# A change to a kernel

A Trainium2 kernel in raw Bass. Each change is traced through the code before it is run; then its result is given, and at the end why.

## The inputs

From the reference program:

~~~python
kernel_name = 'mk_conv_preact_d2_conv_nchw256_r4_c5e8cd'
~~~

The reference program's inputs, by name, type and shape:

~~~text
x: float32 [32, 64, 28, 28]
L0_conv_w1: float32 [256, 64, 3, 3]
L0_conv_bn1_scale: float32 [256]
L0_conv_bn1_bias: float32 [256]
L0_conv_bn1_mean: float32 [256]
L0_conv_bn1_var: float32 [256]
L0_conv_w2: float32 [256, 64, 3, 3]
L0_conv_bn2_scale: float32 [256]
L0_conv_bn2_bias: float32 [256]
L0_conv_bn2_mean: float32 [256]
L0_conv_bn2_var: float32 [256]
L0_conv_lambdas: float32 [4]
L1_conv_masks: float32 [8, 128, 128]
L1_conv_conv_w: float32 [1, 3, 7, 7]
L1_conv_in_gamma: float32 [64]
L1_conv_in_beta: float32 [64]
~~~

## The kernel

This version passes the check below. Parts that the changes do not touch are left out, as marked.

~~~python
from contextlib import ExitStack
import numpy as np
import concourse.bass as bass
from concourse import mybir
ALU = mybir.AluOpType
ACT = mybir.ActivationFunctionType
AX_X = mybir.AxisListType.X
F32 = mybir.dt.float32
BF16 = mybir.dt.bfloat16
F16 = mybir.dt.float16
P = 128
B, C, H, W = 32, 64, 28, 28
HW = H * W
HALF = HW // 2
RH = H // 2
NT = B // 2
G = 4
PW = W + 2
PAD = (H + 2) * PW
KS = 9
CH = 4
CP = CH * W
NJ = H // CH
MB, MH, MW = 8, 128, 128
KW = 7
NCH = 3
EPS = 1e-5
# ... lines 28 to 36 left out
K_RH = K_JOIN + P
K_FIRST = K_RH + H
K_ID = K_FIRST
# ... lines 40 to 42 left out
K_RW = K_SEL + 64
K_N = K_RW + CH * CP
Q_SCALE, Q_BIAS, Q_MEAN, Q_VAR, Q_LAM, Q_GAMMA, Q_BETA, Q_N = 0, 4, 8, 12, 16, 18, 19, 20
CLEARED = 5
BIG = 1024
LOW = 512 - HALF
AT_GROUP = 496
AT_ATT = 392
def wait(eng, sem, count):
    if count > 0:
        eng.wait_ge(sem, count)
def has(t):
    return 0 <= t < NT
def build(nc, x, w1, w2, par, scale1, masks, band_w, cst, out):
    x_v = x.rearrange("(t i) c h w -> t (i c) (h w)", i=2)
    out_v = out.rearrange("(t i) c h w -> t (i c) (h w)", i=2)
# ... lines 59 to 62 left out
    with ctx:
        def sb(name, shape, dt):
            return ctx.enter_context(nc.sbuf_tensor(name, shape, dt))
        def sem(name):
            return ctx.enter_context(nc.semaphore(name))
        X = sb("X", [P, NT, HW], F32)
        o = sb("o", [P, NT, HW], F32)
        signs = sb("signs", [P, HW], F16)
        E = sb("E", [P, 2, PAD], F16)
        round1 = sb("round1", [P, HW], F32)
        first = sb("first", [P, 2, HW], F16)
        round2 = sb("round2", [P, 2, HW], F16)
        gate0 = sb("gate0", [P, 2, HW], F16)
        S2 = sb("S2", [P, 2, 2, PAD], F16)
        RD = sb("RD", [P, 2, 2, 2, HW], F16)
        acc0 = sb("acc0", [P, 2, HW], F32)
        mask_b = sb("mask_b", [P, 2, HW], F32)
        att_b = sb("att_b", [P, 2, HW], F32)
# ... lines 81 to 86 stand in the diff
        veps = sb("veps", [P, 2, NT], F32)
        nm1 = sb("nm1", [P, NT], F32)
        ve1 = sb("ve1", [P, NT], F32)
        r1 = sb("r1", [P, NT], F32)
# ... lines 91 to 93 left out
        nm2 = sb("nm2", [P, NT], F32)
        ve2 = sb("ve2", [P, NT], F32)
        r2 = sb("r2", [P, NT], F32)
        nmr2 = sb("nmr2", [P, NT], F32)
        ve3 = sb("ve3", [P, NT], F32)
        r3 = sb("r3", [P, NT], F32)
        nsc3 = sb("nsc3", [P, NT], F32)
        sc3 = sb("sc3", [P, NT], F32)
        bi3 = sb("bi3", [P, NT], F32)
# ... lines 103 to 107 left out
        cs = sb("cs", [P, K_N], F32)
# ... lines 109 to 124 left out
        part = sb("part", [P, 3, 2], BF16)
# ... lines 126 to 128 left out
        g5 = sb("g5", [P, 2], F32)
        ng5 = sb("ng5", [P, 1], F32)
        mhalf = sb("mhalf", [P, 8], F32)
# ... lines 132 to 135 left out
        mlo = sb("mlo", [CP, MB, NJ], F32)
        mT = sb("mT", [CP, B, NJ], F32)
        mR = sb("mR", [CP, 2, CP], F32)
        def late(t, n, rows=P):
            return o[0:rows, :, :].rearrange("p t n -> p (t n)")[:, t * HW:t * HW + n]
# ... lines 141 to 147 left out
        big = [ctx.enter_context(nc.psum_tensor(f"big{i}", [P, BIG], F32)) for i in range(3)]
        small = [ctx.enter_context(nc.psum_tensor(f"small{i}", [P, 512], F32)) for i in range(2)]
        SLOT = {"c2_0": 0, "c1_1": 0, "c1_0": 1, "y": 1, "c2_1": 2, "join": 2}
        def sums(name, first_half=0, halves=2):
            at = LOW + HALF * first_half
            return big[SLOT[name]][:, at:at + halves * HALF]
# ... lines 154 to 159 stand in the diff
        w1_in = [sem(f"w1_in{q}") for q in range(2)]
        w2_in, par_in, cst_in, mask_in, band_in = (
            sem(n) for n in ("w2_in", "par_in", "cst_in", "mask_in", "band_in"))
        cst_rest, scale_in, half_ones = sem("cst_rest"), sem("scale_in"), sem("half_ones")
        w1_signs, w1_ready, join_ready = sem("w1_signs"), sem("w1_ready"), sem("join_ready")
        scale_sign = sem("scale_sign")
        w2_signs, w2_sums, w2_flips, w2_ready, col_read = (
            sem(n) for n in ("w2_signs", "w2_sums", "w2_flips", "w2_ready", "col_read"))
        cleared, prep, prep_pow, bn1_ready = sem("cleared"), sem("prep"), sem("prep_pow"), sem("bn1_ready")
        parts_ready, mix_ready, beta_ready, beta_sum = (
            sem(n) for n in ("parts_ready", "mix_ready", "beta_ready", "beta_sum"))
        mask_h, mask_hs, mask_hw, mask_mix, mask_turned, mask_rows = (
            sem(n) for n in ("mask_h", "mask_hs", "mask_hw", "mask_mix", "mask_turned", "mask_rows"))
        mask_stored, half_ready, mix_prep = sem("mask_stored"), sem("half_ready"), sem("mix_prep")
        stats = [sem(f"stats{i}") for i in range(3)]
        local = [sem(f"local{i}") for i in range(3)]
        group1, group2 = sem("group1"), sem("group2")
        mean1, mean2 = sem("mean1"), sem("mean2")
        steps1, steps2 = sem("steps1"), sem("steps2")
        var1, var2 = sem("var1"), sem("var2")
        rstd1, rstd2, shift2 = sem("rstd1"), sem("rstd2"), sem("shift2")
        bias1, shift1, square1 = sem("bias1"), sem("shift1"), sem("square1")
        signed, joined, packed = sem("signed"), sem("joined"), sem("packed")
        conv1_done, rounded1, whole1, parted1 = sem("conv1_done"), sem("rounded1"), sem("whole1"), sem("parted1")
        gated0, gated = sem("gated0"), sem("gated")
        conv2_done, rounded2, whole2, split = sem("conv2_done"), sem("rounded2"), sem("whole2"), sem("split")
        y_done, y_added, block_relu, x1_ready = (
            sem(n) for n in ("y_done", "y_added", "block_relu", "x1_ready"))
        mask_bc = [sem(f"mask_bc{i}") for i in range(2)]
        norm2, u_ready, turned, maxed, pooled, mask_col = (
            sem(n) for n in ("norm2", "u_ready", "turned", "maxed", "pooled", "mask_col"))
        att_done, sigm, att_stored = sem("att_done"), sem("sigm"), sem("att_stored")
        warm_ready, att_spread, picks_ready = sem("warm_ready"), sem("att_spread"), sem("picks_ready")
        att_bc = [sem(f"att_bc{i}") for i in range(2)]
# ... lines 194 to 208 stand in the diff
            def load_x(t):
                if has(t):
                    sp.dma_start(X[:, t, :], x_v[t]).then_inc(x_in[t], 16)
            def load_mask(t):
                if not has(t):
                    return
                wait(sp, u_ready, t - 1)
                for i in range(2):
                    sp.dma_start(mask_b[64 * i:64 * i + 64, t % 2, :],
                                 m_dram[t * 2 + i].partition_broadcast(64)).then_inc(mask_bc[t % 2], 16)
            def store_attention(t):
                if has(t) and t % 2:
                    sp.wait_ge(sigm, t // 2 + 1)
                    sp.dma_start(a_group[t // 2], att_s[:, :]).then_inc(att_stored, 16)
            def load_attention(t):
                if not has(t):
                    return
                sp.wait_ge(att_stored, (t // 2 + 1) * 16)
                wait(sp, o_ready, t - 1)
                for i in range(2):
                    sp.dma_start(att_b[64 * i:64 * i + 64, t % 2, :],
                                 a_dram[t * 2 + i].partition_broadcast(64)).then_inc(att_bc[t % 2], 16)
# ... lines 231 to 240 stand in the diff
                sp.dma_start(w1f[:, q, :], w1[:, q, :]).then_inc(w1_in[q], 16)
            load_x(1)
            sp.dma_start(w2f, w2).then_inc(w2_in, 16)
            sp.dma_start(cs[:, K_FIRST:K_N], cst[:, K_FIRST:K_N]).then_inc(cst_rest, 16)
            sp.dma_start(mfull, masks.rearrange("b h w -> h b w")).then_inc(mask_in, 16)
            load_x(2)
            load_x(3)
            sp.dma_start(band[:, :, :], band_w).then_inc(band_in, 16)
            for t in range(4, NT):
                load_x(t)
            for g in range(2):
                sp.wait_ge(mask_rows, g + 1)
                sp.dma_start(m_dram.rearrange("(g b) (j n) -> g (b j) n", g=2, n=CP)[g], mR[:, g, :])\
                  .then_inc(mask_stored, 16)
            sp.wait_ge(mask_stored, 32)
            load_mask(0)
            for k in range(1, NT):
                load_mask(k)
                store_attention(k - 3)
# ... lines 260 to 272 stand in the diff
                flat = S2[:, :, :, :].rearrange("p a q n -> p (a q) n")
                inside = flat[:, :, 2 * PW - 1:2 * PW + 1]
                sides = bass.AP(inside.tensor, inside.offset, [list(inside.ap[0]), list(inside.ap[1]),
# ... lines 276 to 280 left out
            def mix_scales():
# ... lines 282 to 288 left out
                then(pool.tensor_tensor(alpha[:, :], inv[:, 2:4], prm[:, Q_LAM:Q_LAM + 2], ALU.mult))
                then(pool.tensor_scalar(ng5[:, :], prm[:, Q_GAMMA:Q_GAMMA + 1], -SELECTED, None, ALU.mult))
                then(pool.tensor_scalar(g5[:, :], prm[:, Q_GAMMA:Q_GAMMA + 2], SELECTED, None, ALU.mult))
                then(pool.tensor_tensor(kap[:, :], shf[:, 2:4], prm[:, Q_LAM:Q_LAM + 2], ALU.mult))
                pool.tensor_tensor(kaps[:, :], kap[:, 0:1], kap[:, 1:2], ALU.add).then_inc(beta_sum, 1)
# ... lines 294 to 325 left out
            def make_u(t):
                if has(t):
                    pool.wait_ge(norm2, t + 1)
                    pool.wait_ge(mask_bc[t % 2], (t // 2 + 1) * 32)
                    pool.tensor_tensor(o[:, t, :], o[:, t, :], mask_b[:, t % 2, :], ALU.mult).then_inc(u_ready, 1)
            def mask_column(t):
                if not has(t):
                    return
                wait(pool, att_done, t // 2 - 1)
                pool.tensor_copy(red[:, t // 2 % 2, 2, 1:NJ + 1, 2 * (t % 2):2 * (t % 2) + 2].rearrange("p j b -> p b j"),
                                 mT[:, 2 * t:2 * t + 2, :]).then_inc(mask_col, 1)
            def attend(t):
                if has(t):
                    pool.wait_ge(u_ready, t + 1)
                    pool.wait_ge(att_bc[t % 2], (t // 2 + 1) * 32)
                    pool.tensor_tensor(o[:, t, :], o[:, t, :], att_b[:, t % 2, :], ALU.mult).then_inc(o_ready, 1)
            def add_x(t):
                if has(t):
                    pool.wait_ge(block_relu, t + 1)
                    pool.tensor_tensor(X[:, t, :], X[:, t, :], acc0[:, t % 2, :], ALU.add).then_inc(x1_ready, 1)
            def scale3(t):
                if not has(t):
                    return
                one = slice(t, t + 1)
                pool.wait_ge(local[2], t + 1)
                pool.tensor_scalar(ve3[:, one], mv[:, 2, t, 1:2], EPS, None, ALU.add).then_inc(var3, 1)
                pool.wait_ge(var3, t + 1)
                pool.tensor_tensor(r3[:, one], ve3[:, one], mhalf[:, 0:1], ALU.pow).then_inc(rstd3, 1)
                pool.wait_ge(rstd3, t + 1)
                pool.tensor_tensor(nsc3[:, one], r3[:, one], ng5[:, :], ALU.mult).then_inc(nscale3, 1)
                pool.wait_ge(nscale3, t + 1)
# ... lines 357 to 362 stand in the diff
                    pool.tensor_tensor(o[:, t, :], o[:, t, :], X[:, t, :], ALU.add).then_inc(fin_added, 1)
            pool.memset(mhalf[:, :], -0.5).then_inc(half_ready, 1)
            pool.memset(E[:, :, :], 0.0).then_inc(cleared, 1)
            pool.wait_ge(half_ready, 1)
            pool.wait_ge(prep, 1)
            pool.tensor_tensor(rs[:, :], pv[:, :], mhalf[:, 0:4], ALU.pow).then_inc(prep_pow, 1)
# ... lines 369 to 375 left out
                make_bias1(n)
            pool.wait_ge(cleared, CLEARED)
            pool.wait_ge(mask_mix, 8)
# ... lines 379 to 407 stand in the diff
                if not has(t):
                    return
                act.wait_ge(mean1, batch(t) + 1)
                wait(act, joined, t)
                act.activation(signs[:, :], X[:, t, :], ACT.Sign, bias=nm1[:, t:t + 1]).then_inc(signed, 1)
            def pack_signs(t):
# ... lines 414 to 418 left out
                wait(act, conv1_done, t * 2 - 2)
                act.activation(inside(E[:, t % 2, :]), sums("join").rearrange("p (h w) -> p h w", w=W), ACT.Copy)\
                   .then_inc(packed, 1)
            def round_sums1(t, q):
                act.wait_ge(conv1_done, t * 2 + q + 1)
                wait(act, whole1, t * 2 + q)
                act.activation(round1[:, :], sums(f"c1_{q}"), ACT.Copy, bias=ROUND, scale=1.0 / IMG)\
                   .then_inc(rounded1, 1)
                act.wait_ge(rounded1, t * 2 + q + 1)
                wait(act, parted1, t * 2 + q - 1)
                wait(act, gated0, t * 2 + q - 1)
                act.activation(first[:, q, :], round1[:, :], ACT.Copy, bias=-ROUND).then_inc(whole1, 1)
            def round_sums2(t, hh):
                if not has(t):
                    return
                act.wait_ge(conv2_done, t * 2 + hh + 1)
                wait(act, whole2, t * 2 + hh - 1)
                wait(act, split, t * 2 + hh - 1)
                act.activation(round2[:, hh, :], sums(f"c2_{hh}"), ACT.Copy, bias=BASE - MID).then_inc(rounded2, 1)
            def move_back(t, hh):
                if not has(t):
                    return
                act.wait_ge(rounded2, t * 2 + hh + 1)
                wait(act, y_done, (t - 2) * 2 + hh + 1)
                act.activation(RD[:, t % 2, hh, 0, :], round2[:, hh, :], ACT.Copy, bias=-BASE).then_inc(whole2, 1)
            def relu_block(t):
                if has(t):
                    act.wait_ge(y_added, t + 1)
                    act.wait_ge(bias1, batch(t) + 1)
                    act.activation(acc0[:, t % 2, :], acc0[:, t % 2, :], ACT.Relu, bias=b1[:, t:t + 1])\
                       .then_inc(block_relu, 1)
            def normalise2(t):
                if has(t):
                    act.wait_ge(shift2, t + 1)
                    act.activation(o[:, t, :], X[:, t, :], ACT.Identity, bias=nmr2[:, t:t + 1],
                                   scale=r2[:, t:t + 1]).then_inc(norm2, 1)
            def sigmoid(t):
# ... lines 456 to 466 stand in the diff
                    act.activation(o[:, t, :], o[:, t, :], ACT.Relu, bias=bi3[:, t:t + 1],
                                   scale=sc3[:, t:t + 1]).then_inc(fin_relu, 1)
            def sign_w1(q):
# ... lines 470 to 473 left out
            act.dma_start(cs[:, 0:K_FIRST], cst[:, 0:K_FIRST]).then_inc(cst_in, 16)
            act.dma_start(scale_f, scale1.partition_broadcast(P)).then_inc(scale_in, 16)
            act.wait_ge(half_ready, 1)
            act.activation(idle[:, :], mhalf[:, 0:4], ACT.Sign)
# ... lines 478 to 489 left out
            for k in range(NT):
# ... lines 491 to 496 left out
                move_back(k, 1)
                if has(k + 1):
                    round_sums1(k + 1, 1)
# ... lines 500 to 523 stand in the diff
                    dve.wait_ge(x_in[t], 16)
                    stats_of(t, 0, X[:, t, :])
            def stats_x1(t):
                if has(t):
                    dve.wait_ge(x1_ready, t + 1)
# ... lines 529 to 538 stand in the diff
                dve.tensor_scalar(nm[:, a:z], ps[:, 0, :], -1.0, None, ALU.mult).then_inc(mean, 1)
                dve.tensor_scalar(veps[:, n, a:z], ps[:, 1, :], EPS, None, ALU.add).then_inc(chain, 1)
                dve.tensor_tensor(dm[:, n, a:z], mv[:, n, a:z, 0], ps[:, 0, :], ALU.subtract).then_inc(chain, 1)
                dve.wait_ge(chain, 2 * count)
                if z - a == 1:
                    dve.scalar_tensor_tensor(ve[:, a:z], dm[:, n, a:z], dm[:, n, a:z], veps[:, n, a:z],
                                             ALU.mult, ALU.add).then_inc(var, 1)
                    return
                dve.tensor_tensor(dm2[:, a:z], dm[:, n, a:z], dm[:, n, a:z], ALU.mult).then_inc(square1, 1)
                dve.wait_ge(square1, count - 2)
                dve.tensor_tensor(ve[:, a:z], dm2[:, a:z], veps[:, n, a:z], ALU.add).then_inc(var, 1)
# ... lines 550 to 552 left out
            def terms2(t):
                if has(t):
                    dve.wait_ge(group2, t + 1)
                    group_terms(1, t, t + 1, nm2, ve2, mean2, steps2, t + 1, var2)
            def gates(t, q):
# ... lines 558 to 563 left out
                wait(dve, conv2_done, t * 2 - 2)
                dve.scalar_tensor_tensor(inside(S2[:, t % 2, q, :]),
                                         sums(f"c1_{q}").rearrange("p (h w) -> p h w", w=W), thr[:, q:q + 1],
                                         gate0[:, q, :].rearrange("p (h w) -> p h w", w=W), ALU.is_gt, ALU.add)\
                   .then_inc(gated, 1)
            def split_sums(t, hh):
                if has(t):
                    dve.wait_ge(rounded2, t * 2 + hh + 1)
                    wait(dve, y_done, (t - 2) * 2 + hh + 1)
                    dve.scalar_tensor_tensor(RD[:, t % 2, hh, 1, :], round2[:, hh, :], BASE, sums(f"c2_{hh}"),
                                             ALU.subtract, ALU.subtract).then_inc(split, 1)
            def finish_block(t):
                if has(t):
                    dve.wait_ge(y_done, 2 * t + 2)
                    dve.wait_ge(rstd1, batch(t) + 1)
                    wait(dve, x1_ready, t - 1)
                    dve.scalar_tensor_tensor(acc0[:, t % 2, :], X[:, t, :], r1[:, t:t + 1], sums("y"),
                                             ALU.mult, ALU.add).then_inc(y_added, 1)
            def add_x(t):
                dve.wait_ge(block_relu, t + 1)
# ... lines 584 to 610 stand in the diff
                ins.then_inc(prep, 1)
                dve.wait_ge(prep, n_prep[0])
            def scales():
                dve.wait_ge(prep_pow, 1)
                link(dve.tensor_tensor(inv[:, :], prm[:, Q_SCALE:Q_SCALE + 4], rs[:, :], ALU.mult))
                link(dve.tensor_tensor(mshift[:, :], prm[:, Q_MEAN:Q_MEAN + 4], inv[:, :], ALU.mult))
                dve.tensor_tensor(shf[:, :], prm[:, Q_BIAS:Q_BIAS + 4], mshift[:, :], ALU.subtract)\
                   .then_inc(bn1_ready, 1)
            def thresholds():
                dve.wait_ge(bn1_ready, 1)
                link(dve.scalar_tensor_tensor(near[:, :], inv[:, 0:2], -1.0, inv[:, 0:2], ALU.mult, ALU.max))
                link(dve.tensor_scalar(ainv[:, :], near[:, :], 1e-30, None, ALU.max))
                link(dve.reciprocal(near[:, :], ainv[:, :]))
                link(dve.scalar_tensor_tensor(at_near[:, :], shf[:, 0:2], -1.0, near[:, :], ALU.mult, ALU.mult))
                link(dve.tensor_scalar(near[:, :], at_near[:, :], REACH, -REACH, ALU.min, ALU.max))
                link(dve.tensor_scalar(near[:, :], near[:, :], ROUND, ROUND, ALU.add, ALU.subtract))
                link(dve.tensor_tensor(at_near[:, :], near[:, :], ainv[:, :], ALU.mult))
# ... lines 628 to 655 left out
            def mask_work():
                dve.wait_ge(mask_hw, 1)
                ps = small[1][0:CP, 0:MB * NJ].rearrange("p (b j) -> p b j", j=NJ)
# ... lines 659 to 664 left out
                for r in range(n_r):
                    at = (r + 0.5) / n_r - 0.5
                    lo = 0 if at < 0 else 1
# ... lines 668 to 671 left out
                    dve.scalar_tensor_tensor(m_v[:, :, r, :], mhw[:, lo + 1:lo + 1 + MB, :], hi_w, mlo[:, :, :],
                                             ALU.mult, ALU.add).then_inc(mask_mix, 1)
                    dve.wait_ge(mask_mix, 2 * r + 2)
            def keep_mask_rows():
                dve.wait_ge(mask_turned, 1)
                for g in range(2):
                    dve.tensor_copy(mR[:, g, :], small[0][0:CP, CP * g:CP * (g + 1)]).then_inc(mask_rows, 1)
# ... lines 679 to 684 left out
            dve.tensor_scalar(pv[:, :], prm[:, Q_VAR:Q_VAR + 4], EPS, None, ALU.add).then_inc(prep, 1)
# ... lines 686 to 690 left out
            dve.tensor_copy(join_w[:, :], cs[:, K_JOIN:K_JOIN + P]).then_inc(join_ready, 1)
# ... lines 692 to 697 left out
            flip_columns()
            dve.wait_ge(cleared, CLEARED)
            gates(0, 0)
            keep_mask_h()
# ... lines 702 to 709 stand in the diff
                if k in BATCH_STEP:
                    terms1(BATCH_STEP[k])
                stats_x1(k - 1)
# ... lines 713 to 718 stand in the diff
                    mask_work()
                if has(k + 1):
                    gates(k + 1, 1)
                if k == 0:
                    keep_beta()
                    keep_mask_rows()
                finish_block(k)
                reduce_chunks(k - 2, 1)
# ... lines 727 to 750 stand in the diff
                a, z = BATCHES[n]
                pe.wait_ge(local[0], z)
                wait(pe, var1, n)
                if n >= 3:
                    wait(pe, pooled, 3 * (a - 4))
                pe.matmul(group_at(0, z - a), cs[:, K_PAIR:K_PAIR + P],
                          mv[:, 0, a:z, :].rearrange("p t m -> p (t m)"), start=True, stop=True).then_inc(group1, 1)
            def group_2(t):
                if not has(t):
                    return
                pe.wait_ge(local[1], t + 1)
                wait(pe, pooled, 3 * t - 4)
                wait(pe, sigm, (t - 1) // 2)
                pe.matmul(group_at(1), cs[:, K_PAIR:K_PAIR + P], mv[:, 1, t, :], start=True, stop=True)\
                  .then_inc(group2, 1)
            def join(t):
# ... lines 767 to 769 left out
                wait(pe, split if t > 1 else packed, 2 * t - 2 if t > 1 else t)
                for hh in range(2):
                    mm = pe.matmul(sums("join", hh, 1), join_w[:, :], signs[:, HALF * hh:HALF * (hh + 1)],
                                   start=True, stop=True)
                mm.then_inc(joined, 1)
            def window(row0, dy, dx, src):
                at = (row0 + dy) * PW + dx
                return bass.AP(src.tensor, src.offset + at, [list(src.ap[0]), [PW, RH], [1, W]])
            def conv1(t, q):
# ... lines 779 to 784 left out
                for s in range(KS):
                    for hh in range(2):
                        mm = pe.matmul(acc[:, LOW + HALF * hh:LOW + HALF * (hh + 1)],
# ... lines 788 to 791 left out
            def conv2(t, hh):
                pe.wait_ge(gated, 2 * t + 2)
                if hh == 1 and has(t + 1):
                    pe.wait_ge(packed, t + 2)
                acc = big[SLOT[f"c2_{hh}"]]
                for s in range(9):
                    for r in range(2):
                        for q in range(2):
                            mm = pe.matmul(acc[64 * q:64 * q + 64, LOW + HALF * r:LOW + HALF * (r + 1)],
                                           w2t[64 * r:64 * r + 64, s, 64 * q:64 * q + 64],
                                           window(RH * hh, s // 3, s % 3, S2[64 * r:64 * r + 64, t % 2, q, :]),
                                           start=(s == 0), stop=(s == 8))
                mm.then_inc(conv2_done, 1)
            def mix(t, hh):
                if not has(t):
                    return
                pe.wait_ge(split, 2 * t + hh + 1)
                if has(t + 1):
                    pe.wait_ge(gated, 2 * t + 3)
                pe.wait_ge(whole2, 2 * t + hh + 1)
                if t == 0 and hh == 0:
                    pe.wait_ge(mix_ready, 12)
                at = LOW + HALF * hh
                for m in range(6):
                    r, n = m // 3, m % 3
                    for i in range(2):
                        mm = pe.matmul(big[SLOT["y"]][64 * i:64 * i + 64, at:at + HALF], wa[:, i, r, n, :],
                                       RD[:, t % 2, hh, i, HALF * r:HALF * (r + 1)],
                                       start=(m == 0), stop=(m == 5))
                mm.then_inc(y_done, 1)
            def turn(t, n):
                if not has(t):
                    return
# ... lines 825 to 840 stand in the diff
                    return
                pe.wait_ge(pooled, t * 3 + 3)
                pe.wait_ge(mask_col, t + 1)
                if t == 1:
# ... lines 845 to 851 stand in the diff
                mm.then_inc(att_done, 1)
            def keep_clock(n, bank):
                for _ in range(n):
                    pe.matmul(bank[:, LOW:512], warm[:, 0:P], warm[:, :], start=True, stop=True)
            def spread_attention(t):
# ... lines 857 to 871 stand in the diff
                for b in range(MB):
                    mm = pe.matmul(small[0][:, b * H:(b + 1) * H], mfull[:, b, :], cs[:, K_RH:K_RH + H],
                                   start=True, stop=True)
                mm.then_inc(mask_h, 1)
            def resize_mask_w():
# ... lines 877 to 879 left out
                for k in range(CH):
                    mm = pe.matmul(small[1][0:CP, 0:MB * NJ], cs[:, K_RW + CP * k:K_RW + CP * (k + 1)],
                                   mh[:, :, k:H:CH], start=(k == 0), stop=(k == CH - 1))
                mm.then_inc(mask_hw, 1)
            def turn_mask():
                pe.wait_ge(mask_mix, 8)
                pe.wait_ge(mask_hs, 1)
                for g in range(2):
                    mm = pe.matmul(small[0][0:CP, CP * g:CP * (g + 1)],
                                   mT[:, 16 * g:16 * g + 16, :].rearrange("p b j -> p (b j)"),
                                   cs[0:CP, K_ID:K_ID + CP], start=True, stop=True)
                mm.then_inc(mask_turned, 1)
            def sum_weights(across):
# ... lines 893 to 896 left out
                for s in range(9):
                    if across:
                        mm = pe.matmul(small[1][:, 0:2], w2s[:, s, :], half_w[:, 0:P:64],
                                       start=(s == 0), stop=(s == 8))
                    else:
                        mm = pe.matmul(small[0][:, 0:P], half_w[:, :], w2s[:, s, :],
                                       start=(s == 0), stop=(s == 8))
                mm.then_inc(w2_sums, 1)
# ... lines 905 to 911 left out
            keep_clock(14, big[0])
            pe.wait_ge(cst_in, 16)
            group_1(0)
            keep_clock(4, big[0])
            pe.wait_ge(join_ready, 1)
            join(0)
            keep_clock(6, big[0])
# ... lines 919 to 924 left out
            sum_weights(True)
            join(1)
            resize_mask()
# ... lines 928 to 934 stand in the diff
                if has(k + 1):
                    conv1(k + 1, 0)
                if k == 0:
                    group_1(2)
                attention(k - 3)
                turn(k - 2, 0)
                conv2(k, 1)
# ... lines 942 to 945 left out
                group_2(k - 1)
# ... lines 947 to 950 left out
                    turn_mask()
                for hh in range(2):
                    mix(k, hh)
# ... lines 954 to 971 stand in the diff
    f = np.float32
    inv = f(1.0) / f(n_out / n_in)
    kernel = max(inv, f(1.0))
    at = (np.arange(n_out, dtype=f) + f(0.5)) * inv - f(0.5)
    w = np.maximum(f(0), f(1) - np.abs(at[None, :] - np.arange(n_in, dtype=f)[:, None]) / kernel)
    return (w / w.sum(axis=0, keepdims=True)).astype(f)
def constants():
    cst = np.zeros((P, K_N), np.float32)
    cst[:, K_ID:K_ID + P] = np.eye(P)
# ... lines 981 to 1001 left out
    for at, one, two in ((Q_SCALE, L0_conv_bn1_scale, L0_conv_bn2_scale), (Q_BIAS, L0_conv_bn1_bias, L0_conv_bn2_bias),
                         (Q_MEAN, L0_conv_bn1_mean, L0_conv_bn2_mean), (Q_VAR, L0_conv_bn1_var, L0_conv_bn2_var)):
# ... lines 1004 to 1031 left out
~~~

## The check

Each version is built for the chip and then run in the instruction-level simulator with its race detector on. The run must end, and the outputs must be finite and agree with the reference within bounds. A version can fail by a data race, a semaphore race, a deadlock, NaN or inf, wrong values, a read of memory that it has not written, or a refusal by the build. The simulator fills memory that was never written with NaN and refuses most reads of bytes that still belong to an earlier tile. The race detector takes semaphore waits and drains, with what follows from them, as order. Queue order serves between TensorE's matmuls and transposes, except in the row-tile case below; on another engine it does not order a compute instruction's write after an earlier compute instruction's read, whatever the distance. It also counts as data races, when nothing orders them, two engines on one PSUM bank and 32-partition quadrant, reads included; two matmuls from different row tiles of one tiling mode into one bank and quadrant; and two Pool instructions in which different Q7 cores both read or both write the same 16 partitions, the cores being counted from each operand's start partition. A wait on an engine's compute instruction covers its earlier compute instructions. Most reads of SBUF or PSUM bytes last written under another tensor's name are refused, padding included.

## Change 1, to the kernel above

~~~diff
--- before.py
+++ after.py
@@ -81,6 +81,10 @@
         picks = sb("picks", [4 * NJ, 4 * NJ, 64], F32)
         red = sb("red", [CP, 2, NCH, NJ + 2, 4], F32)
         att_s = sb("att_s", [4 * NJ, CP], F32)
+        turn_w = sb("turn_w", [P, P + 2], F32)
+        r2_sq = sb("r2_sq", [P, 1], F32)
+        r2_g5 = sb("r2_g5", [P, 1], F32)
+        r2_ng5 = sb("r2_ng5", [P, 1], F32)
         bnst = sb("bnst", [P, 3, NT, 2, 6], F32)
         mv = sb("mv", [P, 3, NT, 2], F32)
         dm = sb("dm", [P, 2, NT], F32)
@@ -154,6 +158,10 @@
         def inside(padded):
             at = padded[:, PW + 1:PW + 1 + (H - 1) * PW + W]
             return bass.AP(at.tensor, at.offset, [list(at.ap[0]), [PW, H], [1, W]])
+        def att_at(t):
+            if t == NT - 1:
+                return big[2][0:4 * NJ, 0:CP]
+            return small[0][0:4 * NJ, AT_ATT:AT_ATT + CP]
         def group_at(n, t=1):
             return small[1 - n][:, AT_GROUP:AT_GROUP + 2 * t]
         x_in = [sem(f"x_in{t}") for t in range(NT)]
@@ -194,15 +202,23 @@
         o_ready, o_last = sem("o_ready"), sem("o_last")
         var3, rstd3, nscale3, scale3_ready = sem("var3"), sem("rstd3"), sem("nscale3"), sem("scale3_ready")
         fin_relu, fin_added, fin_last = sem("fin_relu"), sem("fin_added"), sem("fin_last")
+        turn_ready, last_scales, last_relus = sem("turn_ready"), sem("last_scales"), sem("last_relus")
+        scale3_last = {t: sem(f"scale3_last{t}") for t in range(11, NT)}
         stored = sem("stored")
         BATCHES = [(0, 1), (1, 2), (2, 4), (4, 8), (8, 16)]
         BATCH_STEP = {2: 3, 6: 4}
         X_STATS = {0: (4, 5), 1: (6, 7, 8), 2: (9, 10), 3: (11, 12), 4: (13, 14), 5: (15,)}
+        def last_stats(t):
+            return {13: 15, 14: 13, 15: 14}.get(t, t)
         def batch(t):
             return next(n for n, (a, z) in enumerate(BATCHES) if a <= t < z)
         POOL_MASKS = NT - 1
         POOL_ATTENDS = NT - 2
         POOL_SUMS = NT - 3
+        ACT_SCALES = NT - 5
+        def last_turn(t, n):
+            return {14: (small[1], big[0][:, 0:512], big[0][:, 512:BIG]),
+                    15: (big[1][:, 0:512], big[1][:, 512:BIG], small[1])}[t][n]
         block = ctx.enter_context(nc.Block())
         @block.sync
         def _(sp):
@@ -231,10 +247,16 @@
             def store_out(t):
                 if not has(t):
                     return
+                if t == NT - 1:
+                    for hh in range(2):
+                        part = slice(HALF * hh, HALF * (hh + 1))
+                        sp.wait_ge(fin_last, 2 + hh)
+                        sp.dma_start(out_v[t][:, part], o[:, t, part]).then_inc(stored, 16)
+                    return
                 if t < POOL_SUMS:
                     sp.wait_ge(fin_added, t + 1)
                 else:
-                    sp.wait_ge(fin_last, t - POOL_SUMS + 1)
+                    sp.wait_ge(fin_last, {14: 1, 13: 4}[t])
                 sp.dma_start(out_v[t], o[:, t, :]).then_inc(stored, 16)
             load_x(0)
             for q in range(2):
@@ -260,13 +282,13 @@
                 if k % 2 == 0:
                     load_attention(k - 4)
                     load_attention(k - 3)
-                store_out(k - 7)
+                store_out(k - 6)
             store_attention(13)
             load_attention(12)
             load_attention(13)
-            for t in range(NT - 7, NT):
+            for t in (10, 14, 15, 11, 13, 12):
                 store_out(t)
-            sp.wait_ge(stored, NT * 16)
+            sp.wait_ge(stored, (NT + 1) * 16)
         @block.gpsimd
         def _(pool):
             def clear_borders():
@@ -357,6 +379,23 @@
                 pool.tensor_scalar(bi3[:, one], mv[:, 2, t, 0:1], nsc3[:, one], g5[:, 1:2], ALU.mult, ALU.add)\
                     .then_inc(scale3_ready, 1)
                 pool.tensor_scalar(sc3[:, one], nsc3[:, one], -1.0, None, ALU.mult).then_inc(scale3_ready, 1)
+            def power3(t):
+                one = slice(t, t + 1)
+                pool.wait_ge(local[2], last_stats(t) + 1)
+                if t == NT - 1:
+                    pool.tensor_scalar(ve3[:, one], mv[:, 2, t, 1:2], r2_sq[:, :], EPS, ALU.mult, ALU.add)\
+                        .then_inc(var3, 1)
+                else:
+                    pool.tensor_scalar(ve3[:, one], mv[:, 2, t, 1:2], EPS, None, ALU.add).then_inc(var3, 1)
+                pool.wait_ge(var3, last_stats(t) + 1)
+                pool.tensor_tensor(r3[:, one], ve3[:, one], mhalf[:, 0:1], ALU.pow).then_inc(rstd3, 1)
+            def last_pair_scales():
+                pool.wait_ge(rstd2, NT)
+                one = r2[:, NT - 1:NT]
+                pool.tensor_tensor(r2_sq[:, :], one, one, ALU.mult).then_inc(last_scales, 1)
+                pool.tensor_tensor(r2_g5[:, :], one, g5[:, 0:1], ALU.mult).then_inc(last_scales, 1)
+                pool.tensor_tensor(r2_ng5[:, :], one, ng5[:, :], ALU.mult).then_inc(last_scales, 1)
+                pool.wait_ge(last_scales, 3)
             def last_sum(t):
                 if has(t):
                     pool.wait_ge(fin_relu, t + 1)
@@ -379,29 +418,33 @@
             for k in range(1, NT):
                 attend(k - 5)
                 add_x(k - 1)
-                last_sum(k - 7)
-                scale3(k - 6)
+                if k < NT - 1:
+                    last_sum(k - 6)
+                    scale3(k - 5)
+                else:
+                    attend(11)
                 if k in BATCH_STEP:
                     power1(BATCH_STEP[k])
                     make_bias1(BATCH_STEP[k])
                 power2(k - 1)
                 mask_column(k - 1)
+                if k == NT - 1:
+                    last_sum(9)
                 make_u(k - 1)
-            attend(11)
             scale3(10)
-            last_sum(9)
             power2(15)
+            last_pair_scales()
             mask_column(15)
+            last_sum(10)
             attend(12)
-            scale3(11)
-            last_sum(10)
             attend(13)
-            scale3(12)
+            power3(11)
+            power3(12)
+            power3(14)
+            power3(15)
+            power3(13)
             last_sum(11)
-            scale3(13)
             last_sum(12)
-            scale3(14)
-            scale3(15)
         @block.scalar
         def _(act):
             def sign_x(t):
@@ -456,11 +499,32 @@
                 if has(t) and t % 2:
                     act.wait_ge(att_done, t // 2 + 1)
                     wait(act, att_stored, t // 2 * 16)
-                    act.activation(att_s[:, :], small[0][0:4 * NJ, AT_ATT:AT_ATT + CP], ACT.Sigmoid).then_inc(sigm, 1)
+                    act.activation(att_s[:, :], att_at(t), ACT.Sigmoid).then_inc(sigm, 1)
             def repeat_picks():
                 act.wait_ge(cst_rest, 16)
                 act.activation(picks[:, :, :], cs[0:4 * NJ, K_ID:K_ID + 4 * NJ].unsqueeze(2)
                                .to_broadcast([4 * NJ, 4 * NJ, 64]), ACT.Copy).then_inc(picks_ready, 1)
+            def make_turn_w():
+                act.wait_ge(rstd2, NT)
+                act.activation(turn_w[:, :], cs[:, K_ID:K_ID + P + 2], ACT.Copy, scale=r2[:, NT - 1:NT])\
+                   .then_inc(turn_ready, 1)
+            def scales_last(t):
+                one = slice(t, t + 1)
+                plus, minus = (r2_g5, r2_ng5) if t == NT - 1 else (g5, ng5)
+                act.wait_ge(rstd3, last_stats(t) + 1)
+                act.activation(nsc3[:, one], r3[:, one], ACT.Copy, scale=minus[:, 0:1]).then_inc(scale3_last[t], 1)
+                act.activation(sc3[:, one], r3[:, one], ACT.Copy, scale=plus[:, 0:1]).then_inc(scale3_last[t], 1)
+                act.wait_ge(scale3_last[t], 1)
+                act.activation(bi3[:, one], mv[:, 2, t, 0:1], ACT.Identity, bias=g5[:, 1:2], scale=nsc3[:, one])\
+                   .then_inc(scale3_last[t], 1)
+                act.wait_ge(scale3_last[t], 3)
+            def relu_last(t, parts=1):
+                scales_last(t)
+                n = HW // parts
+                for m in range(parts):
+                    act.activation(o[:, t, n * m:n * (m + 1)], o[:, t, n * m:n * (m + 1)], ACT.Relu,
+                                   bias=bi3[:, t:t + 1], scale=sc3[:, t:t + 1])\
+                       .then_inc(fin_relu if t < POOL_SUMS else last_relus, 1)
             def last_relu(t):
                 if has(t):
                     act.wait_ge(scale3_ready, 2 * t + 2)
@@ -500,24 +564,26 @@
                 sign_x(k + 2)
                 normalise2(k - 1)
                 pack_signs(k + 2)
-                last_relu(k - 6)
+                if k < NT - 1:
+                    last_relu(k - 5)
+                if k == 3:
+                    repeat_picks()
                 relu_block(k)
             sigmoid(13)
+            make_turn_w()
             last_relu(10)
-            repeat_picks()
-            normalise2(15)
-            last_relu(11)
-            last_relu(12)
             sigmoid(15)
-            last_relu(13)
-            last_relu(14)
-            last_relu(15)
+            relu_last(11)
+            relu_last(12)
+            relu_last(14)
+            relu_last(15, 2)
+            relu_last(13)
         @block.vector
         def _(dve):
             def stats_of(t, n, src):
                 for i in range(2):
                     dve.bn_stats(bnst[:, n, t, i, :], src[:, HALF * i:HALF * (i + 1)]).then_inc(stats[n], 1)
-                dve.wait_ge(stats[n], 2 * t + 2)
+                dve.wait_ge(stats[n], 2 * (last_stats(t) if n == 2 else t) + 2)
                 dve.bn_aggr(mv[:, n, t, :], bnst[:, n, t, :, :]).then_inc(local[n], 1)
             def stats_x(t):
                 if has(t):
@@ -529,10 +595,7 @@
                     stats_of(t, 1, X[:, t, :])
             def stats_o(t):
                 if has(t):
-                    if t < POOL_ATTENDS:
-                        dve.wait_ge(o_ready, t + 1)
-                    else:
-                        dve.wait_ge(o_last, t - POOL_ATTENDS + 1)
+                    dve.wait_ge(o_ready, t + 1)
                     stats_of(t, 2, o[:, t, :])
             def group_terms(n, a, z, nm, ve, mean, chain, count, var):
                 ps = group_at(n, z - a).rearrange("p (t m) -> p m t", m=2)
@@ -584,27 +647,40 @@
                 dve.wait_ge(x1_ready, t)
                 dve.tensor_tensor(X[:, t, :], X[:, t, :], acc0[:, t % 2, :], ALU.add).then_inc(x1_ready, 1)
             def make_u(t):
-                dve.wait_ge(norm2, t + 1)
+                dve.wait_ge(mean2, t + 1)
                 dve.wait_ge(mask_bc[t % 2], (t // 2 + 1) * 32)
                 dve.wait_ge(u_ready, t)
-                dve.tensor_tensor(o[:, t, :], o[:, t, :], mask_b[:, t % 2, :], ALU.mult).then_inc(u_ready, 1)
+                dve.scalar_tensor_tensor(o[:, t, :], X[:, t, :], nm2[:, t:t + 1], mask_b[:, t % 2, :],
+                                         ALU.add, ALU.mult).then_inc(u_ready, 1)
             def reduce_chunks(t, n):
                 if not has(t):
                     return
                 dve.wait_ge(turned, t * 3 + n + 1)
                 wait(dve, att_done, t // 2 - 1)
                 j0, nj = 3 * n, min(3, NJ - 3 * n)
-                ps = small[1 - n % 2][0:CP, 0:nj * (P + 2)].rearrange("p (j m) -> p j m", m=P + 2)
+                bank = last_turn(t, n) if t >= POOL_ATTENDS else small[1 - n % 2]
+                ps = bank[0:CP, 0:nj * (P + 2)].rearrange("p (j m) -> p j m", m=P + 2)
                 dst = [red[:, t // 2 % 2, c, 1 + j0:1 + j0 + nj, 2 * (t % 2):2 * (t % 2) + 2] for c in range(2)]
                 dve.tensor_reduce(dst[1], ps[:, :, 0:P].rearrange("p j (i c) -> p j i c", i=2), AX_X, ALU.max)\
                    .then_inc(maxed, 1)
                 dve.tensor_copy(dst[0], ps[:, :, P:P + 2]).then_inc(pooled, 1)
             def attend_last(t):
-                dve.wait_ge(att_spread, t - POOL_ATTENDS + 1)
-                dve.tensor_tensor(o[:, t, :], o[:, t, :], big[t % 2][:, LOW:LOW + HW], ALU.mult).then_inc(o_last, 1)
-            def last_sum(t):
-                dve.wait_ge(fin_relu, t + 1)
-                dve.tensor_tensor(o[:, t, :], o[:, t, :], X[:, t, :], ALU.add).then_inc(fin_last, 1)
+                n = t - POOL_ATTENDS
+                for hh in range(2):
+                    part = slice(HALF * hh, HALF * (hh + 1))
+                    dve.wait_ge(att_spread, 2 * n + hh + 1)
+                    dve.tensor_tensor(o[:, t, part], o[:, t, part], big[t % 2][:, LOW + HALF * hh:LOW + HALF * (hh + 1)],
+                                      ALU.mult).then_inc(o_last, 1)
+                    dve.wait_ge(o_last, 2 * n + hh + 1)
+                    dve.bn_stats(bnst[:, 2, t, hh, :], o[:, t, part]).then_inc(stats[2], 1)
+                dve.wait_ge(stats[2], 2 * last_stats(t) + 2)
+                dve.bn_aggr(mv[:, 2, t, :], bnst[:, 2, t, :, :]).then_inc(local[2], 1)
+            def last_sum(t, parts=1):
+                n = HW // parts
+                for m in range(parts):
+                    dve.wait_ge(last_relus, {14: 1, 15: 2, 13: 4}[t] + m)
+                    dve.tensor_tensor(o[:, t, n * m:n * (m + 1)], o[:, t, n * m:n * (m + 1)], X[:, t, n * m:n * (m + 1)],
+                                      ALU.add).then_inc(fin_last, 1)
             n_prep = [0]
             def link(ins):
                 n_prep[0] += 1
@@ -702,8 +778,7 @@
             gates(0, 1)
             stats_x(2)
             stats_x(3)
-            for k in range(NT):
-                stats_o(k - 6)
+            for k in range(NT - 1):
                 split_sums(k, 0)
                 if k == 0:
                     terms1(2)
@@ -713,6 +788,7 @@
                 reduce_chunks(k - 2, 0)
                 if has(k + 1):
                     gates(k + 1, 0)
+                stats_o(k - 5)
                 split_sums(k, 1)
                 terms2(k - 1)
                 if k == 0:
@@ -727,24 +803,30 @@
                 reduce_chunks(k - 2, 2)
                 for t in X_STATS.get(k, ()):
                     stats_x(t)
+            split_sums(15, 0)
+            reduce_chunks(13, 0)
+            stats_x1(14)
+            split_sums(15, 1)
+            terms2(14)
+            finish_block(15)
+            reduce_chunks(13, 1)
+            reduce_chunks(13, 2)
             stats_o(10)
             add_x(15)
             stats_x1(15)
-            reduce_chunks(14, 0)
             terms2(15)
+            make_u(15)
+            for t in (14, 15):
+                for n in range(3):
+                    reduce_chunks(t, n)
             stats_o(11)
-            reduce_chunks(14, 1)
-            reduce_chunks(14, 2)
-            make_u(15)
             stats_o(12)
-            for n in range(3):
-                reduce_chunks(15, n)
+            attend_last(14)
+            attend_last(15)
             stats_o(13)
-            for t in range(POOL_ATTENDS, NT):
-                attend_last(t)
-                stats_o(t)
-            for t in range(POOL_SUMS, NT):
-                last_sum(t)
+            last_sum(14)
+            last_sum(15, 2)
+            last_sum(13)
         @block.tensor
         def _(pe):
             def group_1(n):
@@ -825,16 +907,21 @@
                 if n == 0:
                     pe.wait_ge(u_ready, t + 1)
                     wait(pe, var1, sum(k <= t + 2 for k in BATCH_STEP) + 3)
-                    wait(pe, pooled, t * 3)
+                    wait(pe, pooled, t * 3 - 2 if t == 15 else t * 3)
+                    if t == 15:
+                        pe.wait_ge(turn_ready, 1)
                 elif n == 1:
-                    wait(pe, var2, t + 1 if t == 14 else min(t + 2, NT))
-                    wait(pe, sigm, t // 2)
-                else:
+                    if t < POOL_ATTENDS:
+                        wait(pe, var2, t + 2)
+                    wait(pe, sigm, min(t // 2, 6))
+                elif t < POOL_ATTENDS:
                     pe.wait_ge(pooled, t * 3 + 1)
+                bank = last_turn(t, n) if t >= POOL_ATTENDS else small[1 - n % 2]
+                turn = turn_w[:, :] if t == NT - 1 else cs[:, K_ID:K_ID + P + 2]
                 for j in range(3 * n, min(3 * n + 3, NJ)):
                     at = (j - 3 * n) * (P + 2)
-                    mm = pe.matmul(small[1 - n % 2][0:CP, at:at + P + 2], o[:, t, CP * j:CP * (j + 1)],
-                                   cs[:, K_ID:K_ID + P + 2], start=True, stop=True)
+                    mm = pe.matmul(bank[0:CP, at:at + P + 2], o[:, t, CP * j:CP * (j + 1)], turn,
+                                   start=True, stop=True)
                 mm.then_inc(turned, 1)
             def attention(t):
                 if not has(t) or t % 2 == 0:
@@ -845,7 +932,7 @@
                     pe.wait_ge(band_in, 16)
                 for m in range(9):
                     c, dj = m // 3, m % 3
-                    mm = pe.matmul(small[0][0:4 * NJ, AT_ATT:AT_ATT + CP],
+                    mm = pe.matmul(att_at(t),
                                    red[:, t // 2 % 2, c, dj:dj + NJ, :].rearrange("p j b -> p (j b)"),
                                    band[:, m * CH:(m + 1) * CH, :].rearrange("p k w -> p (k w)"),
                                    start=(m == 0), stop=(m == 8))
@@ -857,15 +944,15 @@
                 if t == POOL_ATTENDS:
                     pe.wait_ge(picks_ready, 1)
                     pe.wait_ge(sigm, NT // 2)
-                    pe.wait_ge(y_added, NT)
-                for at in range(0, HW, CP):
-                    row = at // CP * 4 + 2 * (t % 2)
-                    for a, b in ((at, min(at + CP, HALF)), (max(at, HALF), at + CP)):
-                        if a < b:
-                            mm = pe.matmul(big[t % 2][:, LOW + a:LOW + b],
-                                           picks[:, row:row + 2, :].rearrange("p r c -> p (r c)"),
-                                           att_s[:, a - at:b - at], start=True, stop=True)
-                mm.then_inc(att_spread, 1)
+                for hh in range(2):
+                    lo, hi = HALF * hh, HALF * (hh + 1)
+                    for j in range(lo // CP, (hi - 1) // CP + 1):
+                        row = 4 * j + 2 * (t % 2)
+                        a, b = max(lo, CP * j), min(hi, CP * (j + 1))
+                        mm = pe.matmul(big[t % 2][:, LOW + a:LOW + b],
+                                       picks[:, row:row + 2, :].rearrange("p r c -> p (r c)"),
+                                       att_s[:, a - CP * j:b - CP * j], start=True, stop=True)
+                    mm.then_inc(att_spread, 1)
             def resize_mask():
                 pe.wait_ge(mask_in, 16)
                 pe.wait_ge(w2_flips, 1)
@@ -928,7 +1015,7 @@
             pe.wait_ge(col_read, 1)
             keep_clock(8, small[1])
             pe.wait_ge(w2_ready, 1)
-            for k in range(NT):
+            for k in range(NT - 1):
                 conv2(k, 0)
                 if k in BATCH_STEP:
                     group_1(BATCH_STEP[k])
@@ -954,18 +1041,25 @@
                 turn(k - 2, 1)
                 turn(k - 2, 2)
                 join(k + 2)
+            conv2(15, 0)
+            turn(13, 0)
+            conv2(15, 1)
+            mix(15, 0)
+            group_2(14)
+            mix(15, 1)
+            turn(13, 1)
+            turn(13, 2)
             attention(13)
-            for n in range(3):
-                turn(14, n)
-            pe.wait_ge(split, 2 * NT)
-            keep_clock(8, big[2])
+            keep_clock(6, big[2])
+            turn(14, 0)
             group_2(15)
-            keep_clock(10, big[2])
+            turn(14, 1)
+            turn(14, 2)
             for n in range(3):
                 turn(15, n)
-            keep_clock(3, big[2])
+            keep_clock(6, big[2])
             attention(15)
-            keep_clock(2, big[2])
+            keep_clock(2, big[2][:, 512:BIG])
             for t in range(POOL_ATTENDS, NT):
                 spread_attention(t)
 def resize_weights(n_in, n_out):
~~~

### Trace

1. Hunks in order.
 - SBUF: `turn_w`, `r2_sq`, `r2_g5`, `r2_ng5`, about 532 bytes a partition.
 - `att_at(15)` is `big[2][0:28, 0:112]`; other pairs stay in `small[0]`.
 - Semaphores `turn_ready`, `last_scales`, `last_relus`, five `scale3_last`. `last_stats` reorders 13, 14, 15. `last_turn` gives PSUM for turns 14 and 15.
 - SP: stores one step earlier, pair 15 in halves, total 17.
 - Pool: `power3`, `last_pair_scales`; loop shifted, new tail.
 - ACT: `make_turn_w`, `scales_last`, `relu_last`; `normalise2(15)` gone; `repeat_picks` at k=3.
 - DVE: `stats_o(k - 5)`, `make_u(15)` from `X`, `attend_last` by halves, new tail.
 - PE: `turn` banks and waits, `attention` output, `spread_attention` by halves, new tail.

2. Arithmetic of pair 15. `make_u` leaves u = (X + nm2)*mask, without r2. `turn_w` is `cs[:, K_ID:K_ID+P+2]` times r2 per partition, and a turn contracts over partitions, so the turned values and sums carry r2. Then `ve3 = var*r2_sq + EPS`, `sc3 = r3*r2_g5`, `nsc3 = r3*r2_ng5`, `bi3 = mean*nsc3 + g5[:,1]`. That equals the old normalisation; the values agree.

3. Steady loop: does the earlier `stats_o(k-5)` close a cycle? At k=5, Pool does `attend(0)`, `add_x(4)`, then `scale3(0)`, which waits `local[2]` 1. DVE reaches `stats_o(0)` after `stats_x1(4)` (x1_ready 5, already issued by Pool), `reduce_chunks(3,0)` (`make_u(3)` was Pool's k=4) and `gates(6,0)`. None needs Pool work after `scale3(0)`. ACT's `last_relu(0)` follows `normalise2(4)`, whose `power2(4)` comes after `scale3(0)`. `last_sum(k-6)` waits on a Relu from ACT's step k-1. At k=14 the same holds with `stats_o(9)`, o_ready 10. No cycle.

4. SP. At k=14 `load_attention(11)` waits o_ready 10, given by `attend(9)` at Pool k=14. At k=15 `load_mask(15)` waits u_ready 14 and `store_out(9)` waits fin_added 10, from `last_sum(9)` before `make_u(14)`. `load_attention(13)` waits o_ready 13 from `attend(12)`, itself fed by `load_attention(12)`, issued before. `attend(11)` is at k=15. Stores: 0 to 9 in the loop, then 10, 14, 15 twice, 11, 13, 12: 17 DMAs, 272, as waited.

5. Tail, part one. `conv2(15,0)`, `turn(13,0)` (u_ready 14, pooled 39), `conv2(15,1)`, `mix(15,0)` (split 31), `group_2(14)` (local[1] 15, pooled 38, sigm 6), `mix(15,1)` (split 32). DVE: split 31, `reduce_chunks(13,0)`, `stats_x1(14)`, split 32, `terms2(14)`, `finish_block(15)`. `group_2(14)` needs `stats_x1(14)`, before split 32 on DVE; `mix(15,1)` comes after. `turn(13,1)` waits var2 15, from `terms2(14)`, so the group columns of `small[0]` have been read. Consistent.

6. The removed `pe.wait_ge(split, 2 * NT)`: may `keep_clock(6, big[2])` hit a reader of c2_1? `mix(15,1)` waits split 32 earlier on PE, and split 32 follows rounded2 32, so both the ACT and DVE reads are over. Closed. The same wait frees `big[0]` for `turn(14,1)` and `turn(14,2)`.

7. `attention(13)` waits pooled 42, so `small[0]` is read out; `turn(13,1)` waited sigm 6. `turn(14,0)` waits u_ready 15 and pooled 42: `small[1]` is free. `group_2(15)` waits sigm 7, and `sigmoid(13)` is the first ACT item after its loop. The loop ends in `relu_block(15)` on y_added 16, which needs only `finish_block(15)`. `terms2(15)` then gives var2 16, Pool `power2(15)`, rstd2 16, `make_turn_w`. The inner lines of `power2` are left out; one rstd2 per pair fits its use with var2. `turn(15,0)` waits turn_ready 1 and u_ready 16.

8. u_ready 16 is DVE's `make_u(15)`, after `finish_block(15)`, and a wait on an engine's compute instruction covers its earlier compute instructions. `turn(15,2)` reuses `small[1]`, last read by `reduce_chunks(14,0)`, pooled 43 = `t*3 - 2`. Good. Widths: 3*130 = 390 columns, within 512.

9. DVE `make_u(15)`: nm2 by mean2 16, X by the x1_ready 16 wait in `stats_x1(15)`, mask by 256. It writes o[15] directly; earlier staging there, if any, was read in the prologue by engines whose later increments DVE has waited on. The PE reads follow u_ready 16.

10. `attention(15)` writes `big[2]` columns 0:112, bank 0; the clock matmuls before it are on PE's own queue. After it `keep_clock(2, big[2][:, 512:BIG])` writes columns 632:1024, bank 1, so the ACT sigmoid read of bank 0 meets no TensorE write. The Trainium skill's PSUM page makes bank and quadrant the unit of collision; the banks differ.

11. `spread_attention(14)` and `(15)` overwrite `big[0]` and `big[1]`: `attention(15)` waited pooled 48, after every reduction. Halves: j 0 to 3 ends at 392; j 3 to 6 starts at 392 with `att_s[:, 56:112]`. DVE reads bank 0 at att_spread 1 while PE writes bank 1. For pair 15 the counts are 3 and 4. att_s was refilled only after att_stored 112.

12. Counters. `stats[2]` is 26 after pair 12; 14 gives 28 = 2*13+2, 15 gives 30, 13 gives 32. local[2], var3 and rstd3 reach 14, 15, 16 in the same order, matching `last_stats + 1`. last_relus: 14 gives 1, 15 gives 2 and 3, 13 gives 4; the `last_sum` waits agree. fin_last: 1, then 2 and 3, then 4; SP agrees. fin_relu 12 and 13 come from `relu_last(11)` and `(12)`.

13. Producers for the new ACT reads. `nsc3` is waited by `scale3_last[t]` 1, `sc3` and `bi3` by 3; one engine makes all three increments, in order. `r2_g5` is covered by rstd3 15, since Pool finished `last_pair_scales` before. mv and the o reads come through local[2] and rstd3. picks has its own tensor and waits cst_rest.

14. Operands. Copy with an AP scale is an ACTIVATE with a per-partition pointer, which the Trainium skill's ScalarE page allows; bias stays immediate. Pool's `tensor_scalar` with one pointer and an immediate is ordinary and touches SBUF only. All Pool operands start at partition 0. The last-turn matmuls are fp32 with 112 rows out.

15. Pool tail: `scale3(10)` needs `stats_o(10)`, which DVE runs before `terms2(15)`; `mask_column(15)` precedes `last_sum(10)`; `attend(12)` and `attend(13)` precede `power3(11)`, which waits `stats_o(11)`, after the reductions. `attend_last` needs sigm 8, and ACT's `sigmoid(15)` comes before `relu_last(11)`. No cycle.

16. Forecast: no fault found. The riskiest new access is `turn(15,0)` over y in `big[1]` without its old wait; `wait u_ready 16`, behind `finish_block(15)` on DVE, closes it. The remaining doubt lies in left-out lines and the Copy operand form. The version is expected to pass.

Verdict before the run: it passes the check (chance of passing: 85 in 100).

### Result

The version passed the check. It also gave the right result on a Trainium2 chip.

## Why change 1 passed

A near version failed with a data race:

~~~text
PsumBankConflict: PSUM bank conflict (core 0): Activation READ(big2) and the earlier PE WRITE(big2) both use PSUM bank 4, partitions 0-31, and nothing orders them: the earlier instruction is PE instruction #2428 and engine Activation is only synchronized with PE instructions through #2426.
Prior Instruction I-5223 :  PE Matmult out=[dt.float32@big2_set+120:[[1024, 128], [1, 392]]] in=[dt.float16@warm_set:[[392, 128], [1, 392]], dt.float16@warm_set:[[392, 128], [1, 128]]] start_tensor_calc=True stop_tensor_calc=True tile_size=(128, 128) tile_position=(0, 0) 
[cut]
~~~

From that version to this one:

~~~diff
--- before.py
+++ after.py
@@ -251,5 +251,5 @@
                     for hh in range(2):
                         part = slice(HALF * hh, HALF * (hh + 1))
-                        sp.wait_ge(fin_last, 3 + hh)
+                        sp.wait_ge(fin_last, 2 + hh)
                         sp.dma_start(out_v[t][:, part], o[:, t, part]).then_inc(stored, 16)
                     return
@@ -257,5 +257,5 @@
                     sp.wait_ge(fin_added, t + 1)
                 else:
-                    sp.wait_ge(fin_last, {14: 1, 13: 2}[t])
+                    sp.wait_ge(fin_last, {14: 1, 13: 4}[t])
                 sp.dma_start(out_v[t], o[:, t, :]).then_inc(stored, 16)
             load_x(0)
@@ -287,5 +287,5 @@
             load_attention(12)
             load_attention(13)
-            for t in (10, 11, 14, 13, 15, 12):
+            for t in (10, 14, 15, 11, 13, 12):
                 store_out(t)
             sp.wait_ge(stored, (NT + 1) * 16)
@@ -1060,5 +1060,5 @@
             keep_clock(6, big[2])
             attention(15)
-            keep_clock(2, big[2])
+            keep_clock(2, big[2][:, 512:BIG])
             for t in range(POOL_ATTENDS, NT):
                 spread_attention(t)
~~~

The easiest place to break is the end of the PE queue. `att_at(15)` is `big[2][0:4 * NJ, 0:CP]`: columns 0 to 111, partitions 0 to 27. `sigmoid(15)` reads it on ScalarE after `att_done` 8, the increment on the last matmul of `attention(15)`. Clock matmuls issued after that increment are not covered by the wait.

`keep_clock` writes `bank[:, LOW:512]`. Given `big[2][:, 512:BIG]`, it writes columns 632 to 1023, the second bank of `big[2]`, so the sigmoid's bank is left alone.

In the near version `keep_clock(2, big[2])` wrote columns 120 to 511, the same bank as the read. The message prints exactly that: `big2_set+120`, 392 columns, PSUM bank 4, partitions 0-31. ScalarE was synchronised only through PE #2426, likely the last matmul of `attention(15)`; the write was #2428, two later, likely the second clock matmul. The columns are disjoint, so the rule is by bank and quadrant; the message and the check apply it, and the Trainium skill's PSUM page says disjoint columns of one bank × quadrant still collide.

The near version also let `store_out(13)` go at `fin_last` 2, while `last_sum(13)` makes the fourth increment: likely a second race, which the message does not report. Here it waits for 4. The near version on a chip: not run.

The trace in hindsight. Step 10 decided the near version's point: it placed the sigmoid's read in columns 0:112 and the late clock writes in 632:1024, in different banks. Step 12 closed the other differing count, `fin_last` 1, then 2 and 3, then 4.

Step 4 is false where it says "`load_attention(13)` waits o_ready 13 from `attend(12)`": `wait(sp, o_ready, t - 1)` gives 12, from `attend(11)`. The absence of a cycle stands.

Step 16 ranked `turn(15,0)` as riskiest; the near run broke at the clock matmuls instead. Step 7 rested on left-out lines of `power2`, and step 9 left staging in `o` open. The result settles those for the simulator, along with step 16's doubt about the Copy operand form; the chip run gave the right result too.

To carry over. When filler matmuls follow a matmul whose PSUM result another engine reads, and TensorE has not waited for that read, check that they write a different bank (or quadrant) from that read, since the wait on the earlier matmul does not cover the later ones, even at disjoint columns.
